# A change to a kernel

A Trainium2 kernel in Tile. Each change is traced through the code before it is run; then its result is given, and at the end why.

## The reference

~~~python
import numpy as np
import jax
import jax.numpy as jnp
def _softmax(x, axis=-1):
    return jax.nn.softmax(x, axis=axis)
def _gelu(x):
    return jax.nn.gelu(x, approximate=True)
def _silu(x):
    return jax.nn.silu(x)
def _sigmoid(x):
    return jax.nn.sigmoid(x)
def _layernorm(x, axis=-1, eps=1e-05):
    m = jnp.mean(x, axis=axis, keepdims=True)
    v = jnp.var(x, axis=axis, keepdims=True)
    return (x - m) / jnp.sqrt(v + eps)
def _scatter_add(tgt, idx, src, axis=0):
    return tgt.at[idx].add(src)
def _segment_sum(src, seg, n):
    return jax.ops.segment_sum(src, seg, n)
kernel_name = 'mk_gnn_resnorm_d2_gnn_r16_6e7d3a'
def setup_inputs(seed: int=0):
    np.random.seed(seed)
    _w = jnp.asarray
    def _rec_inputs():
        import jax
        import jax.numpy as jnp
        _gk = jax.random.key(seed)
        x = -0.0006008 + 1.001 * jax.random.normal(jax.random.fold_in(_gk, 1), (6250, 256), jnp.float32)
        src = jax.random.randint(jax.random.fold_in(_gk, 2), (100000,), 0, 6250, jnp.int32)
        dst = jnp.minimum((6250 * jax.random.uniform(jax.random.fold_in(_gk, 3), (100000,)) ** 2.0).astype(jnp.int32), 99999)
        _o = jnp.argsort(dst, stable=True)
        src = src[_o]
        dst = dst[_o]
        edge_attr_64 = -9.77346e-05 + 0.999888 * jax.random.normal(jax.random.fold_in(_gk, 12), (100000, 64), jnp.float32)
        return (x, src, dst, edge_attr_64)
    x, src, dst, edge_attr_64 = _rec_inputs()
    def _L0_gnn_setup():
        import jax, jax.numpy as jnp
        import numpy as np
        N_NODES = 625
        N_EDGES = 20000
        D = 256
        key = jax.random.key(seed)
        k1, k2, k3, k4, k5 = jax.random.split(key, 5)
        x = jax.random.normal(k1, (N_NODES, D), dtype=jnp.float32)
        src = jax.random.randint(k2, (N_EDGES,), 0, N_NODES, dtype=jnp.int32)
        dst = jax.random.randint(k3, (N_EDGES,), 0, N_NODES, dtype=jnp.int32)
        s = 1.0 / np.sqrt(D)
        theta_w = jax.random.uniform(k4, (D, D), jnp.float32, -s, s)
        theta_b = jnp.zeros((D,), jnp.float32)
        phi_w = jax.random.uniform(k5, (D, D), jnp.float32, -s, s)
        phi_b = jnp.zeros((D,), jnp.float32)
        return {'x': x, 'src': src, 'dst': dst, 'theta_w': theta_w, 'theta_b': theta_b, 'phi_w': phi_w, 'phi_b': phi_b}
    _L0_gnn_all = _L0_gnn_setup()
    _L0_gnn_in = {k: v for k, v in _L0_gnn_all.items() if k in ('theta_w', 'theta_b', 'phi_w', 'phi_b')}
    del _L0_gnn_all
    def _L1_gnn_setup():
        import jax, jax.numpy as jnp
        import numpy as np
        N_NODES = 3125
        N_EDGES = 50000
        FEAT = 256
        EDIM = 64
        OUT = 256
        key = jax.random.key(seed)
        ks = jax.random.split(key, 12)
        s_in = 1.0 / np.sqrt(FEAT)
        s_u = 1.0 / np.sqrt(OUT + EDIM)
        s_ro = 1.0 / np.sqrt(OUT)
        return {'x': jax.random.normal(ks[0], (N_NODES, FEAT), jnp.float32), 'he': jax.random.normal(ks[1], (N_EDGES, EDIM), jnp.float32), 'src': jax.random.randint(ks[2], (N_EDGES,), 0, N_NODES, jnp.int32), 'dst': jax.random.randint(ks[3], (N_EDGES,), 0, N_NODES, jnp.int32), 'W_in': jax.random.normal(ks[4], (FEAT, OUT), jnp.float32) * s_in, 'b_in': jnp.zeros((OUT,), jnp.float32), 'W_u0': jax.random.normal(ks[5], (OUT + EDIM, OUT), jnp.float32) * s_u, 'b_u0': jnp.zeros((OUT,), jnp.float32), 'W_u1': jax.random.normal(ks[6], (OUT + EDIM, OUT), jnp.float32) * s_u, 'b_u1': jnp.zeros((OUT,), jnp.float32), 'W_ro': jax.random.normal(ks[7], (OUT, OUT), jnp.float32) * s_ro, 'b_ro': jnp.zeros((OUT,), jnp.float32)}
    _L1_gnn_all = _L1_gnn_setup()
    _L1_gnn_in = {k: v for k, v in _L1_gnn_all.items() if k in ('W_in', 'b_in', 'W_u0', 'b_u0', 'W_u1', 'b_u1', 'W_ro', 'b_ro')}
    del _L1_gnn_all
    return {'x': x, 'src': src, 'dst': dst, 'edge_attr_64': edge_attr_64, 'L0_gnn_theta_w': _L0_gnn_in['theta_w'], 'L0_gnn_theta_b': _L0_gnn_in['theta_b'], 'L0_gnn_phi_w': _L0_gnn_in['phi_w'], 'L0_gnn_phi_b': _L0_gnn_in['phi_b'], 'L1_gnn_W_in': _L1_gnn_in['W_in'], 'L1_gnn_b_in': _L1_gnn_in['b_in'], 'L1_gnn_W_u0': _L1_gnn_in['W_u0'], 'L1_gnn_b_u0': _L1_gnn_in['b_u0'], 'L1_gnn_W_u1': _L1_gnn_in['W_u1'], 'L1_gnn_b_u1': _L1_gnn_in['b_u1'], 'L1_gnn_W_ro': _L1_gnn_in['W_ro'], 'L1_gnn_b_ro': _L1_gnn_in['b_ro']}
def reference(x, src, dst, edge_attr_64, L0_gnn_theta_w, L0_gnn_theta_b, L0_gnn_phi_w, L0_gnn_phi_b, L1_gnn_W_in, L1_gnn_b_in, L1_gnn_W_u0, L1_gnn_b_u0, L1_gnn_W_u1, L1_gnn_b_u1, L1_gnn_W_ro, L1_gnn_b_ro):
    import jax
    import jax.numpy as jnp
    def _L0_gnn_ref(x, src, dst, theta_w, theta_b, phi_w, phi_b):
        import jax, jax.numpy as jnp
        import numpy as np
        N_NODES = 625
        N_EDGES = 20000
        D = 256
        x_src = x[src]
        x_dst = x[dst]
        theta_x = (x_dst - x_src) @ theta_w.T + theta_b
        phi_x = x_src @ phi_w.T + phi_b
        e = jax.nn.relu(theta_x + phi_x)
        out = jax.ops.segment_max(e, dst, num_segments=x.shape[0])
        return jnp.where(jnp.isfinite(out), out, 0.0)
    def _L1_gnn_ref(x, he, src, dst, W_in, b_in, W_u0, b_u0, W_u1, b_u1, W_ro, b_ro):
        import jax, jax.numpy as jnp
        import numpy as np
        N_NODES = 3125
        N_EDGES = 50000
        FEAT = 256
        EDIM = 64
        OUT = 256
        n = x.shape[0]
        hv = x @ W_in + b_in
        deg = jax.ops.segment_sum(jnp.ones_like(dst, jnp.float32), dst, num_segments=n)
        has_in = (deg > 0)[:, None]
        for W, b in ((W_u0, b_u0), (W_u1, b_u1)):
            m = jnp.concatenate([hv[src], he], axis=-1)
            m = jax.nn.relu(m @ W + b)
            msg = jax.ops.segment_max(m, dst, num_segments=n)
            hv = jnp.where(has_in, msg + hv, hv)
        return jax.nn.relu(hv @ W_ro + b_ro)
    x = _layernorm(x + _L0_gnn_ref(x, src, dst, L0_gnn_theta_w, L0_gnn_theta_b, L0_gnn_phi_w, L0_gnn_phi_b), axis=-1)
    x = _layernorm(x + _L1_gnn_ref(x, edge_attr_64, src, dst, L1_gnn_W_in, L1_gnn_b_in, L1_gnn_W_u0, L1_gnn_b_u0, L1_gnn_W_u1, L1_gnn_b_u1, L1_gnn_W_ro, L1_gnn_b_ro), axis=-1)
    return x
_drawn_inputs = setup_inputs
def setup_inputs(seed=0):
    import zlib
    import numpy as np
    out = dict(_drawn_inputs(seed))
    spreads = {'L0_gnn_theta_b': (0.0, 0.1),
     'L0_gnn_phi_b': (0.0, 0.1),
     'L1_gnn_b_in': (0.0, 0.1),
     'L1_gnn_b_u0': (0.0, 0.1),
     'L1_gnn_b_u1': (0.0, 0.338),
     'L1_gnn_b_ro': (0.0, 0.315)}
    factors = {}
    for name, (base, spread) in spreads.items():
        noise = np.random.default_rng([zlib.crc32(name.encode()), seed]).standard_normal(out[name].shape)
        drawn = base * np.exp(spread * noise) if base else spread * noise
        out[name] = jnp.asarray(drawn.astype(out[name].dtype))
    for name, factor in factors.items():
        out[name] = (out[name] * factor).astype(out[name].dtype)
    return out
~~~

## The kernel

This version passes the check below. Parts that the changes do not touch are left out, as marked.

~~~python
from contextlib import ExitStack
import concourse.bass as bass
import concourse.tile as tile
from concourse import mybir
from concourse._compat import with_exitstack
from concourse.ap import dram_disjoint_views
F32 = mybir.dt.float32
BF16 = mybir.dt.bfloat16
I32 = mybir.dt.int32
AF = mybir.ActivationFunctionType
OP = mybir.AluOpType
AX = mybir.AxisListType
PSUM = bass.MemoryType.PSUM
DRAM = bass.MemoryType.DRAM
P = 128
N = 6250
D = 256
DE = 64
E = 100000
NT = 49
K = 8
GE = P * K
NG = -(-E // GE)
EP = NG * GE
STEPS = EP // P
W = DE + 2
# ... lines 27 to 40 stand in the diff
        return max(b for b in range(NB) if P * FIRST[b] <= max(p, 0))
    return near(P * t, -SLACK), near(P * (t + 1), SLACK)
SPAN = [span(t) for t in range(NT)]
@with_exitstack
def any_order(
    ctx: ExitStack, tc: tile.TileContext, x, xT, src, dst, he, th_wT, th_b, ph_wT, ph_b,
    w_in, b_in, w_u0, b_u0, w_u1, b_u1, w_ro, b_ro, out,
):
    nc = tc.nc
    const = ctx.enter_context(tc.tile_pool(name="any_const", bufs=1))
    dram = ctx.enter_context(tc.tile_pool(name="any_dram", bufs=1, space=DRAM))
    psum = ctx.enter_context(tc.tile_pool(name="any_psum", bufs=2, space=PSUM))
    jmp = const.tile([P, P], I32)
    nc.gpsimd.iota(jmp, pattern=[[1, P]], base=0, channel_multiplier=-1)
    ident = const.tile([P, P], F32)
    nc.vector.tensor_scalar(ident, jmp, 0.0, None, OP.is_equal)
    below = const.tile([P, P], F32)
    nc.vector.tensor_scalar(below, jmp, 0.0, None, OP.is_lt)
    above = const.tile([P, P], F32)
    nc.vector.tensor_scalar(above, jmp, 0.0, None, OP.is_gt)
    part_i = const.tile([P, 1], I32)
    nc.gpsimd.iota(part_i, pattern=[[0, 1]], base=0, channel_multiplier=1)
    part = const.tile([P, 1], F32)
    nc.vector.tensor_copy(part, part_i)
    col_i = const.tile([P, P], I32)
    nc.gpsimd.iota(col_i, pattern=[[1, P]], base=0, channel_multiplier=0)
    col = const.tile([P, P], BF16)
    nc.vector.tensor_copy(col, col_i)
    ones = const.tile([P, NT], F32)
    nc.vector.memset(ones, 1.0)
    eps = const.tile([P, 1], F32)
    nc.vector.memset(eps, EPS)
    low = const.tile([P, D], F32)
    nc.vector.memset(low, -BIG)
    rows = nc.dram_tensor("any_rows", [EP, W], F32, kind="Internal").ap()
    ways = dram_disjoint_views(rows, K)
    S = dram.tile([EP, D], F32, name="S_any")
    table = [dram.tile([N, D], F32, name=f"any_table{r}") for r in range(3)]
# ... lines 79 to 81 left out
    has = const.tile([P, NT], F32)
    end_i = const.tile([P, NT], I32)
    car_i = const.tile([P, NT], I32)
    lim = const.tile([P, STEPS], F32)
    lim2 = const.tile([P, P], F32)
    order = const.tile([P, STEPS, 2], I32)
    def height(t):
        return min(P, N - t * P)
    def broadcast(v, name):
        t = const.tile([P, D], F32, name=name)
        nc.scalar.dma_start(t, v.partition_broadcast(P))
        return t
    def weight(w, name):
        t = const.tile([P, 2, D], F32, name=name)
        nc.scalar.dma_start(t, w.rearrange("(k p) f -> p k f", p=P))
        return t
    tb = broadcast(th_b, "tb")
    pb = broadcast(ph_b, "pb")
    nc.vector.tensor_add(tb, tb, pb)
    bin_sb = broadcast(b_in, "bin_sb")
    bu = [broadcast(b_u0, "bu0"), broadcast(b_u1, "bu1")]
    bro = broadcast(b_ro, "bro")
    win_sb = weight(w_in, "win_sb")
    wu = [weight(w_u0[:D, :], "wu0"), weight(w_u1[:D, :], "wu1")]
    wro_sb = weight(w_ro, "wro_sb")
    thph = const.tile([P, 2, 2, D], F32)
    nc.scalar.dma_start(thph[:, :, 1, :], th_wT.rearrange("(k p) f -> p k f", p=P))
    nc.scalar.dma_start(thph[:, :, 0, :], ph_wT.rearrange("(k p) f -> p k f", p=P))
    nc.vector.tensor_sub(thph[:, :, 0, :], thph[:, :, 0, :], thph[:, :, 1, :])
    whe = []
    for r, w in enumerate((w_u0, w_u1)):
        t = const.tile([P, 2, D], F32, name=f"whe{r}")
        nc.vector.memset(t, 0.0)
        for s in range(2):
            nc.scalar.dma_start(t[s * DE:(s + 1) * DE, s, :], w[D:, :])
        whe.append(t)
    with tc.tile_pool(name="any_sort1", bufs=1) as one, tc.tile_pool(name="any_sort", bufs=2) as pool:
        full = NG - 1
        rest = (E - full * GE) // K
        d_i = one.tile([P, NG, K], I32)
        s_i = one.tile([P, NG, K], I32)
        nc.vector.memset(d_i[:, full, :], PAD)
        nc.vector.memset(s_i[:, full, :], 0)
        for t, a in ((d_i, dst), (s_i, src)):
            nc.sync.dma_start(t[:, :full, :], a[:full * GE].rearrange("(g p j) -> p g j", p=P, j=K))
            nc.sync.dma_start(t[:rest, full, :], a[full * GE:].rearrange("(p j) -> p j", j=K))
        d_f = one.tile([P, NG * K], F32)
        nc.vector.tensor_copy(d_f, d_i.rearrange("p g j -> p (g j)"))
        bits = one.tile([P, NG * K], I32)
        lo = one.tile([P, NG * K], BF16)
        hi = one.tile([P, NG * K], BF16)
        nc.vector.tensor_scalar(bits, d_i.rearrange("p g j -> p (g j)"), P - 1, None, OP.bitwise_and)
        nc.vector.tensor_copy(lo, bits)
        nc.vector.tensor_scalar(bits, d_i.rearrange("p g j -> p (g j)"), 7, None, OP.arith_shift_right)
        nc.vector.tensor_copy(hi, bits)
        def one_hot(g):
            cut = slice(g * K, (g + 1) * K)
            ol = pool.tile([P, K, P], BF16, name="ol")
            nc.vector.tensor_tensor(ol, col.unsqueeze(1).to_broadcast([P, K, P]),
                                    lo[:, cut].unsqueeze(2).to_broadcast([P, K, P]), OP.is_equal)
            oh = pool.tile([P, K, NT], BF16, name="oh")
            nc.vector.tensor_tensor(oh, col[:, :NT].unsqueeze(1).to_broadcast([P, K, NT]),
                                    hi[:, cut].unsqueeze(2).to_broadcast([P, K, NT]), OP.is_equal)
            return ol, oh
        hist = psum.tile([P, 512], F32, tag="a", name="hist")
        for g in range(NG):
            ol, oh = one_hot(g)
            for j in range(K):
                nc.tensor.matmul(hist[:, :NT], ol[:, j, :], oh[:, j, :], start=(g == 0 and j == 0),
                                 stop=(g == NG - 1 and j == K - 1))
        cnt = one.tile([P, NT], F32)
        nc.vector.tensor_copy(cnt, hist[:, :NT])
        nc.vector.tensor_scalar(has, cnt, 0.0, None, OP.is_gt)
        incl = one.tile([P, NT], F32)
        nc.vector.tensor_tensor_scan(incl, ones, cnt, 0.0, OP.mult, OP.add)
        before = psum.tile([P, 512], F32, tag="a", name="before")
# ... lines 158 to 167 left out
        quot_i = one.tile([P, NT], I32)
        nc.vector.tensor_scalar(quot_i, end, 1.0 / STEPS, None, OP.mult)
# ... lines 170 to 173 left out
        nc.vector.scalar_tensor_tensor(over, owner, float(STEPS), end, OP.mult, OP.subtract)
# ... lines 175 to 186 left out
        for g in range(NG):
# ... lines 188 to 192 left out
            line = pool.tile([P, K, W], F32, name="line", bufs=4)
# ... lines 194 to 199 left out
            ol, oh = one_hot(g)
# ... lines 201 to 226 left out
            pos = pool.tile([P, K], I32, name="pos", bufs=4)
# ... lines 228 to 234 left out
        keep = one.tile([P, STEPS], F32)
# ... lines 236 to 250 left out
    node = ctx.enter_context(tc.tile_pool(name="any_node", bufs=1))
    x_sb = node.tile([P, NT, D], F32)
    h_sb = node.tile([P, NT, D], F32)
    early = ctx.enter_context(tc.tile_pool(name="any_early", bufs=1))
    for t in range(NT):
# ... lines 256 to 259 left out
        ps = psum.tile([P, 512], F32, tag="c", name="ps0", bufs=4)
# ... lines 261 to 267 left out
    work = ctx.enter_context(tc.tile_pool(name="any_work", bufs=2))
    def edges(r):
# ... lines 270 to 272 left out
        for c in range(STEPS // K):
            run = work.tile([P, K, D], F32, name="run", bufs=2)
            for j in range(K):
                s = c * K + j
                nc.gpsimd.indirect_dma_start(
                    out=run[:, j, :], out_offset=None, in_=table[r],
                    in_offset=bass.IndirectOffsetOnAxis(ap=order[:, s, 0:1], axis=0))
            if r > 0:
                hr = work.tile([P, K, DE], F32, name="hr", bufs=3)
                nc.scalar.dma_start(hr, R_v[:, c * K:(c + 1) * K, :DE])
                hp = psum.tile([P, 512], F32, tag="a", name="hp")
                for q in range(K // 2):
                    nc.tensor.transpose(hp[:, q * P:(q + 1) * P], hr[:, 2 * q:2 * q + 2, :].rearrange("p s f -> p (s f)"), ident)
                hT = work.tile([P, K // 2, P], F32, name="hT")
                nc.scalar.copy(hT.rearrange("p q e -> p (q e)"), hp)
                for q in range(K // 2):
                    ps = psum.tile([P, 512], F32, tag="c", name="psh", bufs=4)
                    nc.tensor.matmul(ps, hT[:, q, :], whe[r - 1].rearrange("p s f -> p (s f)"),
                                     start=True, stop=True)
                    two = run[:, 2 * q:2 * q + 2, :].rearrange("p s f -> p (s f)")
                    nc.vector.tensor_add(two, two, ps)
            for j in range(K):
                s = c * K + j
                if s:
                    nc.vector.scalar_tensor_tensor(run[:, j, :], prev, lim[:, s:s + 1], run[:, j, :],
# ... lines 298 to 300 left out
        lp = psum.tile([P, 512], F32, tag="b", name="lp")
        for k in range(2):
            nc.tensor.transpose(lp[:, k * P:(k + 1) * P], prev[:, k * P:(k + 1) * P], ident)
        cT = work.tile([P, 2, P], F32, name="cT")
        for k in range(2):
            nc.vector.tensor_tensor_scan(cT[:, k, :], lim2, lp[:, k * P:(k + 1) * P], -BIG, OP.min, OP.max)
        cp = psum.tile([P, 512], F32, tag="b", name="cp")
        for k in range(2):
            nc.tensor.transpose(cp[:, k * P:(k + 1) * P], cT[:, k, :], ident)
        cs = work.tile([P, D], F32, name="cs")
        nc.vector.tensor_copy(cs, cp[:, :D])
        nc.sync.dma_start(carry[r][:P, :], cs)
    def best(r, t, n):
        m = work.tile([P, D], F32, name="m", bufs=3)
        nc.gpsimd.indirect_dma_start(out=m[:n], out_offset=None, in_=S,
                                     in_offset=bass.IndirectOffsetOnAxis(ap=end_i[:n, t:t + 1], axis=0))
        v = work.tile([P, D], F32, name="v", bufs=3)
# ... lines 318 to 321 left out
    def norm(dest, a, n):
        st = work.tile([P, nc.vector.BN_STATS_DIM], F32, name="st")
        nc.vector.bn_stats(st[:n], a)
        mv = work.tile([P, nc.vector.BN_AGGR_DIM], F32, name="mv")
        nc.vector.bn_aggr(mv[:n], st[:n])
        sd = work.tile([P, 1], F32, name="sd")
        nc.scalar.activation(sd[:n], mv[:n, 1:2], AF.Sqrt, bias=eps[:n])
        rs = work.tile([P, 1], F32, name="rs")
        nc.vector.reciprocal(rs[:n], sd[:n])
        nc.vector.tensor_scalar(dest, a, mv[:n, 0:1], rs[:n], OP.subtract, OP.mult)
    def project(a, n, w):
        tp = psum.tile([P, 512], F32, tag="b", name="tp")
        for k in range(2):
            nc.tensor.transpose(tp[:, k * P:k * P + n], a[:, k * P:(k + 1) * P], ident[:n, :n])
        aT = work.tile([P, 2, P], F32, name="aT", bufs=3)
        nc.scalar.copy(aT[:, :, :n], tp[:, :2 * P].rearrange("p (k e) -> p k e", k=2)[:, :, :n])
        ps = psum.tile([P, 512], F32, tag="c", name="psp", bufs=4)
        for k in range(2):
            nc.tensor.matmul(ps[:n, :D], aT[:, k, :n], w[:, k, :], start=(k == 0), stop=(k == 1))
        return ps[:n, :D]
    def to_table(r, t, n):
        ps = project(h_sb[:n, t, :], n, wu[r - 1])
        g1 = work.tile([P, D], F32, name="g", bufs=3)
        nc.vector.tensor_add(g1[:n], ps, bu[r - 1][:n])
        nc.scalar.dma_start(table[r][t * P:t * P + n, :], g1[:n])
    edges(0)
    for t in range(NT):
        n = height(t)
        m = best(0, t, n)
        nc.vector.tensor_add(m[:n], m[:n], h_sb[:n, t, :])
        nc.vector.tensor_scalar(m[:n], m[:n], 0.0, has[:n, t:t + 1], OP.max, OP.mult)
        nc.vector.tensor_add(m[:n], m[:n], x_sb[:n, t, :])
        norm(x_sb[:n, t, :], m[:n], n)
        ps = project(x_sb[:n, t, :], n, win_sb)
        nc.vector.tensor_add(h_sb[:n, t, :], ps, bin_sb[:n])
        to_table(1, t, n)
    for r in (1, 2):
        edges(r)
        for t in range(NT):
            n = height(t)
            m = best(r, t, n)
            nc.vector.tensor_scalar(m[:n], m[:n], 0.0, has[:n, t:t + 1], OP.max, OP.mult)
            nc.vector.tensor_add(h_sb[:n, t, :], h_sb[:n, t, :], m[:n])
            if r == 1:
                to_table(2, t, n)
            else:
                ps = project(h_sb[:n, t, :], n, wro_sb)
                o = work.tile([P, D], F32, name="g", bufs=3)
                nc.vector.tensor_add(o[:n], ps, bro[:n])
                nc.vector.scalar_tensor_tensor(o[:n], o[:n], 0.0, x_sb[:n, t, :], OP.max, OP.add)
                y = work.tile([P, D], F32, name="y")
                norm(y[:n], o[:n], n)
                nc.sync.dma_start(out[t * P:t * P + n, :], y[:n])
@with_exitstack
def gnn_kernel(
    ctx: ExitStack, tc: tile.TileContext, x, xT, src, dst, he, th_wT, th_b, ph_wT, ph_b,
    w_in, b_in, w_u0, b_u0, w_u1, b_u1, w_ro, b_ro, pos, heT, xTn, xn, w_inT, out,
):
    nc = tc.nc
    const = ctx.enter_context(tc.tile_pool(name="const", bufs=1))
    dram = ctx.enter_context(tc.tile_pool(name="dram", bufs=1, space=DRAM))
    table = [dram.tile([ROWS, D], F32, name=f"table{r}") for r in range(3)]
    jmp = const.tile([P, P], I32)
    nc.gpsimd.iota(jmp, pattern=[[1, P]], base=0, channel_multiplier=-1)
    ident = const.tile([P, P], F32)
    nc.vector.tensor_scalar(ident, jmp, 0.0, None, OP.is_equal)
    above = const.tile([P, P], F32)
    nc.vector.tensor_scalar(above, jmp, 0.0, None, OP.is_gt)
    every = const.tile([P, P], F32)
    nc.vector.memset(every, 1.0)
    col_i = const.tile([P, P], I32)
    nc.gpsimd.iota(col_i, pattern=[[1, P]], base=0, channel_multiplier=0)
    col = const.tile([P, P], BF16)
    nc.vector.tensor_copy(col, col_i)
    col_f = const.tile([P, P], F32)
    nc.vector.tensor_copy(col_f, col_i)
    floor = const.tile([1, NB], F32)
    nc.vector.memset(floor, 0.0)
    ceil = const.tile([1, NB], F32)
    nc.vector.memset(ceil, float(PAD))
    for b in range(1, NB):
        done = [t for t in range(NT) if SPAN[t][1] < b]
        ahead = [t for t in range(NT) if SPAN[t][0] >= b]
        if done:
            nc.vector.memset(floor[:, b:b + 1], float(P * (done[-1] + 1)))
        if ahead:
# ... lines 408 to 439 stand in the diff
            out_of = pro.tile([1, 2, NB], F32, name="out_of", bufs=1)
            nc.vector.tensor_tensor(out_of[:, 0, :], fd[0:1, :], floor, OP.is_lt)
            nc.vector.tensor_tensor(out_of[:, 1, :], fd[0:1, :], ceil, OP.is_gt)
            bad = pro.tile([1, 1], F32, name="bad", bufs=1)
            nc.vector.tensor_reduce(bad, out_of.rearrange("p a b -> p (a b)"), AX.X, OP.max)
            nc.vector.tensor_max(downs[0:1, :], downs[0:1, :], bad)
# ... lines 446 to 452 stand in the diff
                "p (b s) -> p b s", s=BLOCKS[0]), AX.X, OP.min)
# ... lines 454 to 465 stand in the diff
                w = min(2, PART - i)
                ps = pps.tile([P, 512], F32, name="ps0")
                for q in range(w):
                    for k in range(2):
# ... lines 470 to 479 stand in the diff
        any_order(tc, x, xT, src, dst, he, th_wT, th_b, ph_wT, ph_b, w_in, b_in, w_u0, b_u0, w_u1, b_u1,
                  w_ro, b_ro, out)
    with cmp.Else():
        in_order(tc, locals())
@with_exitstack
def in_order(ctx: ExitStack, tc: tile.TileContext, g):
    nc = tc.nc
    table, ident, above, every, col, col_f = (g[n] for n in ("table", "ident", "above", "every", "col", "col_f"))
    whole, lim, lo, hi, s_s, fd, pd, ld, nd = (g[n] for n in ("whole", "lim", "lo", "hi", "s_s", "fd", "pd", "ld", "nd"))
    heT, xTn, xn, out = (g[n] for n in ("heT", "xTn", "xn", "out"))
    ctx.enter_context(tc.manual_schedule())
# ... lines 491 to 497 stand in the diff
    end_i = one.tile([P, NT], I32, name="end_i")
    eps = one.tile([P, 1], F32, name="eps")
    nc.vector.memset(eps, EPS)
    ones = one.tile([P, NT], F32, name="ones")
    nc.vector.memset(ones, 1.0)
    def weight(w, name):
        t = one.tile([P, 2, D], F32, name=name)
        nc.scalar.dma_start(t, w.rearrange("(k p) f -> p k f", p=P))
        return t
    def line(v, name):
        t = one.tile([1, D], F32, name=name)
        nc.scalar.dma_start(t, v.rearrange("(o f) -> o f", o=1))
        return t
    th = weight(g["th_wT"], "th")
    tb, pb = line(g["th_b"], "tb"), line(g["ph_b"], "pb")
    wcat = one.tile([P, 2, 2 * D], F32, name="wcat")
# ... lines 514 to 524 stand in the diff
    bro = line(g["b_ro"], "bro")
    whe = []
    for r, w in enumerate((g["w_u0"], g["w_u1"])):
        t = one.tile([P, 2, D], F32, name=f"whe{r}")
        nc.vector.memset(t, 0.0)
        for s in range(2):
            nc.scalar.dma_start(t[s * DE:(s + 1) * DE, s, :], w[D:, :])
        whe.append(t)
    link = one.tile([P, NB], F32, name="link")
    nc.vector.tensor_scalar(link, whole, 2.0 * BIG, -BIG, OP.mult, OP.add)
# ... lines 535 to 537 left out
    nid = one.tile([P, NB], F32, name="nid")
    def lanes():
        goes = one.tile([P, NB], F32, name="goes")
        nc.vector.tensor_tensor(goes, ld, nd, OP.is_equal)
        nc.vector.tensor_mul(goes, goes, whole)
        nc.vector.tensor_scalar(goes, goes, -1.0, 1.0, OP.mult, OP.add)
        cross = one.tile([P, NB], F32, name="cross")
        nc.vector.tensor_tensor(cross, fd, pd, OP.is_equal)
        nc.vector.tensor_mul(goes, goes, cross)
        nc.vector.scalar_tensor_tensor(nid, fd, 1.0, goes, OP.add, OP.mult)
        nc.vector.tensor_scalar(nid, nid, -1.0, None, OP.add)
    def fuse(i):
        ps = psum.tile([P, 512], F32, tag="pr", name="fuse_p")
        for k in range(2):
# ... lines 552 to 574 stand in the diff
        nc.vector.tensor_copy(cnt, hist[:, :NT])
        ps = psum.tile([P, 512], F32, tag="pr", name="sums")
        nc.tensor.matmul(ps[:, :NT], above, cnt, start=True, stop=True)
        nc.tensor.matmul(ps[:, 64:64 + NT], every, cnt, start=True, stop=True)
        sums.append(ps)
        nc.vector.tensor_scalar(has, cnt, 0.0, None, OP.is_gt)
    def ends_b():
        lower, total = sums[0][:, :NT], sums[0][:, 64:64 + NT]
        nc.vector.tensor_tensor_scan(incl, ones, total, 0.0, OP.mult, OP.add)
# ... lines 584 to 588 left out
    def stats(a, name):
        st = work.tile([P, nc.vector.BN_STATS_DIM], F32, name="st")
        nc.vector.bn_stats(st, a)
        mv = work.tile([P, nc.vector.BN_AGGR_DIM], F32, name="mv", bufs=4)
        nc.vector.bn_aggr(mv, st)
        sd = work.tile([P, 1], F32, name="sd", bufs=4)
        nc.scalar.activation(sd, mv[:, 1:2], AF.Sqrt, bias=eps)
        return mv, sd
    def norm(dest, a, mv, sd):
        nc.vector.reciprocal(sd, sd)
        nc.vector.tensor_scalar(dest, a, mv[:, 0:1], sd, OP.subtract, OP.mult)
    def turned(a):
        tp = psum.tile([P, 512], F32, tag="tp", name="tp")
        for k in range(2):
            nc.tensor.transpose(tp[:, k * P:(k + 1) * P], a[:, k * P:(k + 1) * P], ident)
        aT = work.tile([P, 2, P], F32, name="aT")
        nc.scalar.copy(aT.rearrange("p k e -> p (k e)"), tp[:, :2 * P])
        return aT
# ... lines 607 to 614 stand in the diff
        def at(slot, f, *a):
            tasks.setdefault(slot, []).append((f, a))
        S_w, S_r = S[r]
        carried_in = []
        pending = []
        def sources(s):
            if s % K == 0:
                runs[s // K] = work.tile([P, K, D], F32, name="run", bufs=4)
            nc.gpsimd.indirect_dma_start(
# ... lines 624 to 630 stand in the diff
            hp[i] = psum.tile([P, 512], F32, tag="he", name="hp", bufs=3)
            if r > 0:
                nc.tensor.matmul(hp[i], hT[c][:, q, :], whe[r - 1].rearrange("p s f -> p (s f)"), start=True, stop=False)
            nc.tensor.matmul(hp[i], ident, runs[c][:, 2 * q:2 * q + 2, :].rearrange("p s f -> p (s f)"),
                             start=(r == 0), stop=True)
        def over_lanes(b, last):
            lp = psum.tile([P, 512], F32, tag="tp", name="lp")
            nc.tensor.transpose(lp[:, 2 * P:3 * P], link[:, b:b + 1].to_broadcast([P, P]), ident)
            lim2 = work.tile([P, P], F32, name="lim2")
            nc.scalar.copy(lim2, lp[:, 2 * P:3 * P])
            for k in range(2):
                nc.tensor.transpose(lp[:, k * P:(k + 1) * P], last[:, k * P:(k + 1) * P], ident)
            to, of = cT[b % 2], cT[(b + 1) % 2]
            def scan():
                for k in range(2):
                    nc.vector.tensor_tensor_scan(to[:, k, 1:], lim2, lp[:, k * P:(k + 1) * P],
                                                 of[:, k, P:] if b else 0.0, OP.min, OP.max)
                if b:
                    nc.scalar.copy(to[:, :, 0:1], of[:, :, P:])
                else:
                    nc.vector.memset(to[:, :, 0:1], 0.0)
            def back():
                cp = psum.tile([P, 512], F32, tag="tp", name="cp")
                for k in range(2):
                    nc.tensor.transpose(cp[:, k * P:(k + 1) * P], to[:, k, :P], ident)
                carried_in.append(b)
                nc.scalar.copy(cs[:, b % KEPT, :D], cp[:, :D])
            at(FIRST[b] + BLOCKS[b], scan)
            at(FIRST[b] + BLOCKS[b] + 1, back)
        def node(t, g, b):
# ... lines 661 to 663 left out
            def rows():
                o["m"] = work.tile([P, D], F32, name="m", bufs=7)
                i = nc.gpsimd.indirect_dma_start(
                    out=o["m"], out_offset=None, in_=S_r[:P * (FIRST[SPAN[t][1]] + BLOCKS[SPAN[t][1]]), :],
                    in_offset=bass.IndirectOffsetOnAxis(ap=end_i[:, t:t + 1], axis=0))
                for w in pending:
                    tc.add_manual_dep(i.ins, w.ins.name, mybir.DependencyInfo(
                        mybir.DependencyClass.Sync, mybir.DependencyReason.DATA), reason="rows of S")
                pending.clear()
            def picks():
                o["pick"] = []
                for blk in range(SPAN[t][0], SPAN[t][1] + 1):
                    p = work.tile([P, P], F32, name="pick", bufs=4)
                    nc.vector.tensor_scalar(p, col_f, nid[:, blk:blk + 1], float(-P * t), OP.subtract, OP.is_equal)
                    o["pick"].append((blk, p))
            def carried():
                assert max(carried_in) - SPAN[t][0] < KEPT
                o["v"] = psum.tile([P, 512], F32, tag="v", name="v", bufs=1)
# ... lines 682 to 698 stand in the diff
            def first_d():
                o["mv"] = stats(o["m"], "m")
            def first_e():
# ... lines 702 to 713 stand in the diff
            def next_b():
                nc.vector.tensor_add(h_sb[:, t, :], h_sb[:, t, :], o["m"])
                o["aT"] = turned(h_sb[:, t, :])
            def next_c():
                o["ps"] = times(o["aT"], wu1 if r == 1 else wro, bu1 if r == 1 else bro, D)
# ... lines 719 to 746 stand in the diff
            at(8, lanes)
            for i in range(2):
                at(10 + i, fuse, i)
            at(12, fuse_b)
            for i in range(NT // PART):
                at(14 + 8 * i, lambda i=i: nc.sync.dma_start(x_sb[:, i * PART:(i + 1) * PART, :],
                                                             xn[:, i * PART:(i + 1) * PART, :]))
            for c in range(NG):
                at(3 * c + 4, count, c)
            begin = 3 * NG + 6
            at(begin - 2, ends_a)
            at(begin - 1, ends_b)
        gap = (4, 4, 6)[r]
# ... lines 760 to 772 stand in the diff
            c, j = divmod(s, K)
            if r > 0:
                if s == 0:
                    for i in range(4):
                        features(i)
                elif j == 0 and c + 3 < NG:
# ... lines 779 to 785 stand in the diff
            if s > FIRST[blk]:
                nc.vector.scalar_tensor_tensor(cur, prev, lim[:, s:s + 1], row, OP.min, OP.max)
# ... lines 788 to 797 stand in the diff
            for f, a in tasks.pop(s, ()):
                f(*a)
        while tasks:
            for f, a in tasks.pop(min(tasks)):
                f(*a)
    for r in range(3):
        sweep(r)
def kernel(x, src, dst, edge_attr_64, L0_gnn_theta_w, L0_gnn_theta_b, L0_gnn_phi_w, L0_gnn_phi_b,
           L1_gnn_W_in, L1_gnn_b_in, L1_gnn_W_u0, L1_gnn_b_u0, L1_gnn_W_u1, L1_gnn_b_u1,
           L1_gnn_W_ro, L1_gnn_b_ro):
    import numpy as np
    import concourse.bacc as bacc
# ... lines 810 to 816 stand in the diff
    d, p, s = laid(dst, PAD), laid(dst, PAD, -1), laid(src, 0)
    flat = np.concatenate([b.reshape(-1) for b in d])
    nxt = np.concatenate([flat[1:], np.full(1, -1, flat.dtype)])
    edge = [np.stack([b[:, 0] for b in d], 1), np.stack([b[:, 0] for b in p], 1), np.stack([b[:, -1] for b in d], 1),
# ... lines 821 to 827 stand in the diff
        ("theta_wT", np.asarray(L0_gnn_theta_w).T), ("theta_b", L0_gnn_theta_b),
        ("phi_wT", np.asarray(L0_gnn_phi_w).T), ("phi_b", L0_gnn_phi_b),
        ("W_in", L1_gnn_W_in), ("b_in", L1_gnn_b_in), ("W_u0", L1_gnn_W_u0), ("b_u0", L1_gnn_b_u0),
        ("W_u1", L1_gnn_W_u1), ("b_u1", L1_gnn_b_u1), ("W_ro", L1_gnn_W_ro), ("b_ro", L1_gnn_b_ro),
        ("pos", pos), ("heT", heT), ("xTn", xn.T.reshape(2, P, ROWS).transpose(1, 0, 2)),
        ("xn", xn.reshape(NT, P, D).transpose(1, 0, 2)), ("W_inT", np.asarray(L1_gnn_W_in).T),
    ]
    nc = bacc.Bacc("TRN2", target_bir_lowering=False, num_devices=1)
    arrays, args = {}, []
    for name, a in given:
        a = np.ascontiguousarray(a)
        arrays[f"in_{name}"] = a
        args.append(nc.dram_tensor(f"in_{name}", a.shape, mybir.dt.from_np(a.dtype), kind="ExternalInput").ap())
    args.append(nc.dram_tensor("out", (N, D), F32, kind="ExternalOutput").ap())
# ... lines 842 to 845 left out
~~~

## The check

Each version is built for the chip and then run in the instruction-level simulator with its race detector on. The run must end, and the outputs must be finite and agree with the reference within bounds. A version can fail by a data race, a semaphore race, a deadlock, NaN or inf, wrong values, a read of memory that it has not written, or a refusal by the build. The simulator fills memory that was never written with NaN and refuses most reads of bytes that still belong to an earlier tile. Tile gives a tile its slot at its first write; tiles of one tag take their slots in the order in which the code first writes them, while other ready work may be reordered; a deadlock over slots is found when the kernel is built.

## Change 1, to the kernel above

~~~diff
--- before.py
+++ after.py
@@ -27,14 +27,16 @@
 PAD = P * NT - 1
 BIG = 1.7e38
 EPS = 1e-5
-BLOCKS = [56] * 12 + [48, 32, 16, 16]
+BLOCKS = [56] * 12 + [48, 32, 16, 8, 6]
 NB = len(BLOCKS)
+FS = sum(BLOCKS)
+FE = P * FS
 FIRST = [sum(BLOCKS[:b]) for b in range(NB)]
 PART = 7
 ROWS = P * NT
 AHEAD = 2 * K
 KEPT = 7
-SLACK = 950
+SLACK = 600
 def span(t):
     def near(n, off):
         p = E * (min(n, N) / N) ** 0.5 + off
@@ -408,32 +410,32 @@
             nc.vector.memset(ceil[:, b:b + 1], float(P * ahead[0] - 1))
     ends_sb = const.tile([P, 4, NB], I32)
     fd, pd, ld, nd = (ends_sb[:, i, :] for i in range(4))
-    s_s = const.tile([P, STEPS], I32)
+    s_s = const.tile([P, FS], I32)
     whole = const.tile([P, NB], F32)
-    lim = const.tile([P, STEPS], F32)
+    lim = const.tile([P, FS], F32)
     breaks = const.tile([P, 1], I32)
-    lo = const.tile([P, STEPS], BF16)
-    hi = const.tile([P, STEPS], BF16)
+    lo = const.tile([P, FS], F32)
+    hi = const.tile([P, FS], BF16)
     with tc.manual_schedule(), tc.tile_pool(name="pro", bufs=2) as pro, \
             tc.tile_pool(name="pro_ps", bufs=4, space=PSUM) as pps:
         wd = pro.tile([P, 2, D], F32, name="wd", bufs=1)
         wt = pro.tile([P, 2, D], F32, name="wt", bufs=1)
-        nc.scalar.dma_start(wd, ph_wT.rearrange("(k p) f -> p k f", p=P))
+        nc.sync.dma_start(wd, ph_wT.rearrange("(k p) f -> p k f", p=P))
         nc.scalar.dma_start(wt, th_wT.rearrange("(k p) f -> p k f", p=P))
-        dp = pro.tile([P, 2 * STEPS], I32, name="dp", bufs=1)
-        d_s, p_s = dp[:, :STEPS], dp[:, STEPS:]
+        dp = pro.tile([P, 2 * FS], I32, name="dp", bufs=1)
+        d_s, p_s = dp[:, :FS], dp[:, FS:]
         parts = []
         for g in range(NT // PART):
             xg = pro.tile([P, 2, PART * P], F32, name="xg", bufs=NT // PART)
             nc.sync.dma_start(xg, xTn[:, :, g * PART * P:(g + 1) * PART * P])
             parts.append(xg)
             if g == 0:
-                nc.sync.dma_start(dp, pos[:, 4 * NB:4 * NB + 2 * STEPS])
+                nc.sync.dma_start(dp, pos[:, 4 * NB:4 * NB + 2 * FS])
                 nc.sync.dma_start(ends_sb.rearrange("p a b -> p (a b)"), pos[:, :4 * NB])
-        nc.sync.dma_start(s_s, pos[:, 4 * NB + 2 * STEPS:])
+        nc.sync.dma_start(s_s, pos[:, 4 * NB + 2 * FS:])
         nc.vector.tensor_sub(wd, wd, wt)
         def check():
-            down = pro.tile([P, STEPS], F32, name="down", bufs=1)
+            down = pro.tile([P, FS], F32, name="down", bufs=1)
             nc.vector.tensor_tensor(down, p_s, d_s, OP.is_gt)
             downs = pro.tile([P, 1], F32, name="downs", bufs=1)
             nc.vector.tensor_reduce(downs, down, AX.X, OP.max)
@@ -446,7 +448,7 @@
             breaks_p = pps.tile([P, 512], F32, name="breaks_p", bufs=1)
             nc.tensor.matmul(breaks_p[:, :1], every, downs, start=True, stop=True)
             nc.vector.tensor_copy(breaks, breaks_p[:, :1])
-            keep = pro.tile([P, STEPS], F32, name="down", bufs=1)
+            keep = pro.tile([P, FS], F32, name="down", bufs=1)
             nc.vector.tensor_tensor(keep, p_s, d_s, OP.is_equal)
             alike = BLOCKS.count(BLOCKS[0])
             nc.vector.tensor_reduce(whole[:, :alike], keep[:, :alike * BLOCKS[0]].rearrange(
@@ -454,12 +456,11 @@
             for b in range(alike, NB):
                 nc.vector.tensor_reduce(whole[:, b:b + 1], keep[:, FIRST[b]:FIRST[b] + BLOCKS[b]], AX.X, OP.min)
             nc.vector.tensor_scalar(lim, keep, 2.0 * BIG, -BIG, OP.mult, OP.add)
-            bits = pro.tile([P, STEPS], I32, name="bits", bufs=1)
+            bits = pro.tile([P, FS], I32, name="bits", bufs=1)
             nc.vector.tensor_scalar(bits, d_s, P - 1, None, OP.bitwise_and)
-            nc.vector.tensor_copy(lo, bits)
+            nc.vector.tensor_scalar(lo, bits, -1.0, None, OP.mult)
             nc.vector.tensor_scalar(bits, d_s, 7, None, OP.arith_shift_right)
             nc.vector.tensor_copy(hi, bits)
-        turn = 0
         for g, xg in enumerate(parts):
             g0 = pro.tile([P, PART, D], F32, name="g0", bufs=3)
             for i in range(0, PART, 2):
@@ -470,10 +471,9 @@
                         nc.tensor.matmul(ps[:, q * D:(q + 1) * D], xg[:, k, (i + q) * P:(i + q + 1) * P], wd[:, k, :],
                                          start=(k == 0), stop=(k == 1))
                 put = g0[:, i:i + w, :].rearrange("p a f -> p (a f)")
-                (nc.scalar.copy if turn % 2 else nc.vector.tensor_copy)(put, ps[:, :w * D])
-                turn += 1
+                nc.scalar.copy(put, ps[:, :w * D])
             nc.sync.dma_start(table[0][g * PART * P:(g + 1) * PART * P, :].rearrange("(a p) f -> p a f", p=P), g0)
-            if g == 2:
+            if g == 0:
                 check()
     bad = nc.values_load(breaks[0:1, 0:1], min_val=0, max_val=P)
     with tc.If(bad > 0) as cmp:
@@ -491,7 +491,7 @@
     one = ctx.enter_context(tc.tile_pool(name="one", bufs=1))
     work = ctx.enter_context(tc.tile_pool(name="work", bufs=2))
     psum = ctx.enter_context(tc.tile_pool(name="psum", bufs=2, space=PSUM))
-    S = [dram_disjoint_views(nc.dram_tensor(f"S{r}", [EP, D], F32, kind="Internal").ap(), 2) for r in range(3)]
+    S = [dram_disjoint_views(nc.dram_tensor(f"S{r}", [FE, D], F32, kind="Internal").ap(), 2) for r in range(3)]
     x_sb = one.tile([P, NT, D], F32, name="x_sb")
     h_sb = one.tile([P, NT, D], F32, name="h_sb")
     has = one.tile([P, NT], F32, name="has")
@@ -514,11 +514,9 @@
     nc.scalar.dma_start(wcat[:, :, :D], g["w_in"].rearrange("(k p) f -> p k f", p=P))
     winT = weight(g["w_inT"], "winT")
     wu0 = weight(g["w_u0"][:D, :], "wu0")
-    bcat = one.tile([1, 2 * D], F32, name="bcat")
-    nc.scalar.dma_start(bcat[:, :D], g["b_in"].rearrange("(o f) -> o f", o=1))
     binT = one.tile([P, 2], F32, name="binT")
     nc.scalar.dma_start(binT, g["b_in"].rearrange("(k p) -> p k", p=P))
-    bu0 = line(g["b_u0"], "bu0")
+    b2 = line(g["b_u0"], "b2")
     wu1 = weight(g["w_u1"][:D, :], "wu1")
     bu1 = line(g["b_u1"], "bu1")
     wro = weight(g["w_ro"], "wro")
@@ -552,23 +550,32 @@
             nc.tensor.matmul(ps[:, :D], winT[:, k, i * P:(i + 1) * P], wu0[:, k, :], start=(k == 0), stop=(k == 1))
         nc.scalar.copy(wcat[:, i, D:], ps[:, :D])
     def fuse_b():
-        ps = psum.tile([P, 512], F32, tag="pr", name="fuse_p")
-        for k in range(2):
-            nc.tensor.matmul(ps[:1, :D], binT[:, k:k + 1], wu0[:, k, :], start=(k == 0), stop=(k == 1))
-        nc.vector.tensor_add(bcat[:, D:], ps[:1, :D], bu0)
+        for b, w in ((b2, wu0), (bu1, wu1), (bro, wro)):
+            ps = psum.tile([P, 512], F32, tag="pr", name="fuse_p")
+            for k in range(2):
+                nc.tensor.matmul(ps[:1, :D], binT[:, k:k + 1], w[:, k, :], start=(k == 0), stop=(k == 1))
+            nc.vector.tensor_add(b, b, ps[:1, :D])
         nc.vector.tensor_add(tb, tb, pb)
     hist = psum.tile([P, 512], F32, tag="v", name="hist", bufs=1)
+    none = one.tile([P, NT], BF16, name="none")
+    nc.vector.memset(none, 0.0)
     def count(c):
-        cut = slice(c * K, (c + 1) * K)
-        ol = work.tile([P, K, P], BF16, name="ol", bufs=1)
-        nc.vector.tensor_tensor(ol, col.unsqueeze(1).to_broadcast([P, K, P]),
-                                lo[:, cut].unsqueeze(2).to_broadcast([P, K, P]), OP.is_equal)
+        k = min(K, FS - c * K)
+        b = max(i for i in range(NB) if FIRST[i] <= c * K)
+        tiles = [t for t in range(NT) if SPAN[t][0] <= b <= SPAN[t][1]]
+        t0, w = tiles[0], len(tiles)
+        off = work.tile([P, K, P], BF16, tag="pt", name="off", bufs=4)
+        for j in range(k):
+            nc.scalar.activation(off[:, j, :], col_f, AF.Abs, bias=lo[:, c * K + j:c * K + j + 1])
+        ol = work.tile([P, K, P], BF16, tag="pt", name="ol", bufs=4)
+        nc.scalar.activation(ol[:, :k, :], off[:, :k, :], AF.Relu, scale=-1.0, bias=every[:, 0:1])
         oh = work.tile([P, K, NT], BF16, name="oh", bufs=1)
-        nc.vector.tensor_tensor(oh, col[:, :NT].unsqueeze(1).to_broadcast([P, K, NT]),
-                                hi[:, cut].unsqueeze(2).to_broadcast([P, K, NT]), OP.is_equal)
-        for j in range(K):
-            nc.tensor.matmul(hist[:, :NT], ol[:, j, :], oh[:, j, :], start=(c == 0 and j == 0),
-                             stop=(c == NG - 1 and j == K - 1))
+        nc.vector.tensor_tensor(oh[:, :k, :w], col[:, t0:t0 + w].unsqueeze(1).to_broadcast([P, k, w]),
+                                hi[:, c * K:c * K + k].unsqueeze(2).to_broadcast([P, k, w]), OP.is_equal)
+        if c == 0:
+            nc.tensor.matmul(hist[:, :NT], ol[:, 0, :], none, start=True, stop=False)
+        for j in range(k):
+            nc.tensor.matmul(hist[:, t0:t0 + w], ol[:, j, :], oh[:, j, :w], start=False, stop=(c == NG - 1 and j == k - 1))
     cnt, incl, end = (one.tile([P, NT], F32, name=n) for n in ("cnt", "incl", "end"))
     sums = []
     def ends_a():
@@ -607,8 +614,9 @@
     def times(aT, w, b, n, tag="pr"):
         ps = psum.tile([P, 512], F32, tag=tag, name="prod", bufs=3 if tag == "he" else 2)
         for k in range(2):
-            nc.tensor.matmul(ps[:, :n], aT[:, k, :], w[:, k, :], start=(k == 0), stop=False)
-        nc.tensor.matmul(ps[:, :n], every[0:1, :], b, start=False, stop=True)
+            nc.tensor.matmul(ps[:, :n], aT[:, k, :], w[:, k, :], start=(k == 0), stop=(k == 1 and b is None))
+        if b is not None:
+            nc.tensor.matmul(ps[:, :n], every[0:1, :], b, start=False, stop=True)
         return ps
     def sweep(r):
         tasks = {}
@@ -624,7 +632,7 @@
                 out=runs[s // K][:, s % K, :], out_offset=None, in_=table[r],
                 in_offset=bass.IndirectOffsetOnAxis(ap=s_s[:, s:s + 1], axis=0))
         def features(c):
-            hT[c] = work.tile([P, K // 2, P], F32, name="hT", bufs=4)
+            hT[c] = work.tile([P, K // 2, P], F32, tag="pt", name="hT", bufs=4)
             nc.scalar.dma_start(hT[c].rearrange("p q e -> p (q e)"), heT[c])
         def pair(i):
             c, q = divmod(i, K // 2)
@@ -682,17 +690,19 @@
                 for blk, p in o["pick"]:
                     nc.tensor.matmul(o["v"][:, :N1], p, cs[:, blk % KEPT, :N1], start=(blk == SPAN[t][0]),
                                      stop=(blk == SPAN[t][1]))
-                if r == 0:
-                    o["h"] = times(o["xT"], th, tb, D, tag="he")
             def x_in():
                 o["xT"] = work.tile([P, 2, P], F32, name="xT", bufs=3)
                 nc.sync.dma_start(o["xT"], xTn[:, :, t * P:(t + 1) * P])
+            def theta():
+                o["h"] = times(o["xT"], th, tb, D, tag="he")
+            def theta_out():
+                nc.scalar.copy(h_sb[:, t, :], o["h"][:, :D])
             def first_a():
                 no = work.tile([P, 1], F32, name="no")
                 nc.vector.tensor_scalar(no, o["v"][:, D:D + 1], -1.0, BIG, OP.add, OP.mult)
                 nc.vector.scalar_tensor_tensor(o["m"], o["v"][:, :D], no, o["m"], OP.add, OP.max)
             def first_b():
-                nc.vector.tensor_add(o["m"], o["m"], o["h"][:, :D])
+                nc.vector.tensor_add(o["m"], o["m"], h_sb[:, t, :])
                 nc.scalar.activation(o["m"], o["m"], AF.Relu, scale=has[:, t:t + 1])
             def first_c():
                 nc.vector.tensor_add(o["m"], o["m"], x_sb[:, t, :])
@@ -702,12 +712,15 @@
                 norm(x_sb[:, t, :], o["m"], *o["mv"])
                 o["aT"] = turned(x_sb[:, t, :])
             def first_f():
-                o["ps"] = times(o["aT"], wcat, bcat, 2 * D)
+                o["g"] = times(o["aT"], wcat[:, :, D:], b2, D)
             def first_g():
+                o["ps"] = times(o["aT"], wcat[:, :, :D], None, D)
+            def first_h():
                 new = work.tile([P, D], F32, name="new", bufs=3)
-                nc.scalar.copy(new, o["ps"][:, D:])
+                nc.scalar.copy(new, o["g"][:, :D])
+                nc.scalar.dma_start(table[1][t * P:(t + 1) * P, :], new)
+            def first_i():
                 nc.scalar.copy(h_sb[:, t, :], o["ps"][:, :D])
-                nc.sync.dma_start(table[1][t * P:(t + 1) * P, :], new)
             def next_a():
                 nc.vector.tensor_max(o["m"], o["m"], o["v"][:, :D])
                 nc.scalar.activation(o["m"], o["m"], AF.Relu, scale=has[:, t:t + 1])
@@ -719,28 +732,31 @@
             def next_d():
                 new = work.tile([P, D], F32, name="new", bufs=3)
                 nc.scalar.copy(new, o["ps"][:, :D])
-                nc.sync.dma_start(table[2][t * P:(t + 1) * P, :], new)
+                nc.scalar.dma_start(table[2][t * P:(t + 1) * P, :], new)
             def last_d():
                 nc.vector.scalar_tensor_tensor(o["m"], o["ps"][:, :D], 0.0, x_sb[:, t, :], OP.max, OP.add)
             def last_e():
                 o["mv"] = stats(o["m"], "m")
             def last_f():
-                y = work.tile([P, D], F32, name="new", bufs=3)
-                norm(y, o["m"], *o["mv"])
-                nc.sync.dma_start(out[t * P:t * P + n, :], y[:n])
+                o["y"] = work.tile([P, D], F32, name="new", bufs=3)
+                norm(o["y"], o["m"], *o["mv"])
+            def last_g():
+                nc.scalar.dma_start(out[t * P:t * P + n, :], o["y"][:n])
             at(g, rows)
             if r == 0:
-                at(b - 12, x_in)
+                at(8 * t + 8, x_in)
+                at(8 * t + 20, theta)
+                at(8 * t + 21, theta_out)
             at(b - 3, picks)
             at(b - 2, carried)
             if r == 0:
                 for i, f in ((0, first_a), (1, first_b), (3, first_c), (4, first_d), (6, first_e), (7, first_f),
-                             (9, first_g)):
+                             (8, first_g), (9, first_h), (10, first_i)):
                     at(b + i, f)
             else:
                 for i, f in ((0, next_a), (2, next_b), (3, next_c)):
                     at(b + i, f)
-                for i, f in ((5, next_d),) if r == 1 else ((5, last_d), (6, last_e), (8, last_f)):
+                for i, f in ((5, next_d),) if r == 1 else ((5, last_d), (6, last_e), (8, last_f), (9, last_g)):
                     at(b + i, f)
         begin = 0
         if r == 0:
@@ -760,13 +776,13 @@
         b = 0
         for t in range(NT):
             e = max(FIRST[SPAN[t][1]] + BLOCKS[SPAN[t][1]], begin)
-            b = max(b + (gap if b < STEPS else 3), e + 4, min(e + AHEAD + 4, STEPS + 4))
+            b = max(b + (gap if b < FS else 3), e + 4, min(e + AHEAD + 4, FS + 4))
             node(t, max(e, b - AHEAD - 4), b)
         runs, hT, hp = {}, {}, {}
         prev = None
         blk = 0
-        for s in range(-AHEAD, STEPS):
-            if s + AHEAD < STEPS:
+        for s in range(-AHEAD, FS):
+            if s + AHEAD < FS:
                 sources(s + AHEAD)
             if s < 0:
                 continue
@@ -779,7 +795,7 @@
                     features(c + 3)
             if s == 0:
                 pair(0)
-            if s % 2 == 0 and s + 2 < STEPS:
+            if s % 2 == 0 and s + 2 < FS:
                 pair(s // 2 + 1)
             cur = runs[c][:, j, :]
             row = hp[s // 2][:, (s % 2) * D:(s % 2 + 1) * D]
@@ -788,10 +804,11 @@
             else:
                 nc.vector.tensor_copy(cur, row)
             prev = cur
-            if j == K - 1:
-                size = BLOCKS[blk]
-                to = S_w[P * FIRST[blk]:P * (FIRST[blk] + size), :].rearrange("(p s) f -> p s f", p=P)
-                pending.append(nc.sync.dma_start(to[:, s - FIRST[blk] - j:s - FIRST[blk] + 1, :], runs.pop(c)))
+            if j == K - 1 or s >= FS - 4 and s % 2:
+                k = 2 if s > FS - 4 else j + 1
+                to = S_w[P * FIRST[blk]:P * (FIRST[blk] + BLOCKS[blk]), :].rearrange("(p s) f -> p s f", p=P)
+                at_ = s + 1 - k - FIRST[blk]
+                pending.append(nc.sync.dma_start(to[:, at_:at_ + k, :], runs[c][:, j + 1 - k:j + 1, :]))
             if s == FIRST[blk] + BLOCKS[blk] - 1:
                 over_lanes(blk, prev)
                 blk += 1
@@ -810,7 +827,7 @@
     from concourse.bass_utils import run_bass_kernel_spmd
     def laid(a, pad, first=None):
         a = np.asarray(a)
-        a = np.concatenate([a, np.full((EP - E,) + a.shape[1:], pad, a.dtype)])
+        a = np.concatenate([a, np.full((FE - E,) + a.shape[1:], pad, a.dtype)])
         if first is not None:
             a = np.concatenate([np.full(1, first, a.dtype), a[:-1]])
         return [a[P * f:P * (f + n)].reshape((P, n) + a.shape[1:]) for f, n in zip(FIRST, BLOCKS)]
@@ -821,7 +838,8 @@
             np.stack([nxt[P * f:P * (f + n)].reshape(P, n)[:, -1] for f, n in zip(FIRST, BLOCKS)], 1)]
     pos = np.concatenate(edge + [np.concatenate(a, 1) for a in (d, p, s)], 1).astype(np.int32)
     heT = np.concatenate(laid(edge_attr_64, 0), 1)
-    heT = heT.reshape(P, STEPS // K, K // 2, 2 * DE).transpose(1, 3, 2, 0).reshape(STEPS // K, P, K // 2 * P)
+    heT = np.pad(heT, ((0, 0), (0, NG * K - FS), (0, 0)))
+    heT = heT.reshape(P, NG, K // 2, 2 * DE).transpose(1, 3, 2, 0).reshape(NG, P, K // 2 * P)
     xn = np.concatenate([np.asarray(x), np.zeros((ROWS - N, D), np.float32)])
     given = [
         ("x", x), ("xT", np.asarray(x).T), ("src", src), ("dst", dst), ("he", edge_attr_64),
~~~

### Trace

1. The hunks, in order.
- `BLOCKS` ends 8, 6: `NB` = 17, `FS` = 672+48+32+16+8+6 = 782, `FE` = 100096; `SLACK` 600 narrows `SPAN`.
- `s_s`, `lim`, `lo`, `hi`, `dp`, `down`, `keep`, `bits` become `FS` wide; `lo` is F32; `wd` loads on `nc.sync`.
- `lo` = −bits; all `g0` copies on ScalarE; `check()` at `g == 0`.
- `S{r}` has `FE` rows.
- `bcat` goes; `b2`, `bu1`, `bro` each receive `b_in @ W`.
- `count`: one-hot by Abs and Relu, tag "pt" (bufs 4), window `t0:t0+w` of `hist`, zeroing matmul on `none`.
- `times` accepts `b is None`; `hT` joins "pt".
- `theta`, `theta_out` write `h_sb` early; `first_f` to `first_i` split the product over tag "pr"; stores move to ScalarE's queue; `last_g`.
- Sweep bounds use `FS`; the tail stores of `S` are split; the host pads to `FE` and `heT` to `NG*K`.

2. Does sorted input still take `in_order`? A tile boundary n sits at edge count E·sqrt(n/N), binomial with deviation at most sqrt(100000/4) ≈ 158. `SLACK` 600 is 3.8 deviations. If exceeded, `bad > 0` selects `any_order`, which still uses `STEPS` and is untouched.

3. Tail of the sweep. `FIRST[15]` = 768, `FIRST[16]` = 776; `NG` = 98, chunk 97 holds s = 776..781, k = 6. The condition `j == K - 1 or s >= FS - 4 and s % 2`, with FS−4 = 778:
- s = 775: j = 7, k = 8, `at_` = 0, block 15 complete.
- s = 777: 777 < 778, no store. s = 778: even, no store.
- s = 779: j = 3, `s > FS - 4` true, k = 2, `at_` = 780−2−776 = 2, rows 2:4 from `runs[c][:, 2:4]`.
- s = 781: j = 5, k = 2, `at_` = 4, rows 4:6.

Steps 0 and 1 of block 16 (s = 776, 777) are never stored. Rows `99328 + 6p` and `99328 + 6p + 1` of `S_w` stay unwritten for every p. In the earlier version 784 steps divided by 8 and every chunk was stored whole.

4. Are those rows read? `rows()` gathers `S_r[:P * (FIRST[..] + BLOCKS[..])]` at `end_i[:, t]`. The layout `(p s) f -> p s f` makes the row of `S` equal to the sorted edge position, so a node's running maximum within its lane lies at its last edge. The lines that finish `end_i` (584 to 588) are left out; the printed scan `incl` over `total` and `lower` give cumulative counts. Block 16 covers positions 99328..100095, real edges up to 99999: 672 edges. Degree near n = 6250 is E/(2·sqrt(nN)) = 8, so about 84 nodes (6166..6249, all in tile 48, since 6144 maps to position about 99150) end there. An end position falls on step 0 or 1 with chance 1/3: about 28 nodes gather unwritten rows. `SPAN[48][1]` = 16, so the gather view spans all 100096 rows and the index is in bounds. The rows gathered for `o["m"]` are NaN in sweep 0, and likewise for `S1`, `S2`.

5. Does the NaN survive? `first_a` computes `max(v + no, m)` with `OP.add, OP.max`. Whether the max passes or drops a NaN, the Trainium skill does not say. If it passes, NaN flows through `first_b`, `stats`, `turned`, `times` into `table[1]` and `out`. If it drops, `m` becomes `v + no` with `no` = −BIG where no carry exists, Relu gives 0, and the values are finite but wrong. The NaN already stands in the unwritten rows of `S0` that the gather reads either way.

6. Is anything met earlier, at build? Slots for r = 0: `begin` = 300. `theta` for t is at 8t+20, at most 404; `first_b` at b+1. For t = 0, b ≥ 304. Tiles with e = `begin`: b grows by 4 from 320, so b+1 ≈ 321+4t against 8t+21, larger for t < 75. `theta_out` precedes `first_b` for all 49 tiles, and `first_i` overwrites `h_sb` after that read.

7. Tag "he" (bufs 3): `pair(s//2+1)` at even s holds `hp[s/2]` and `hp[s/2+1]`; `theta` at even slot 8t+20 takes the third, and `theta_out` at the next slot reads it before `pair` at s+2 asks again, by which time `hp[s/2]` is also read. `xT` (bufs 3): written 8t+8, read 8t+20, two live. Tag "pr" (bufs 2): `g` lives b+7..b+9, `ps` b+8..b+10; with the smallest gap 3 the next `g` at b+10 reuses the slot freed at b+9, the next `ps` at b+11 the one freed at b+10. No cycle appears. `theta` at slot 20 follows `fuse_b` at 12, so `tb` holds both biases.

8. PSUM banks: "pr" 2, "tp" 2, "he" 3, "v" 1 = 8, unchanged. `hist` is released by `ends_a` at 298, before any `carried` at b−2 ≥ 302. SBUF: "pt" is 4 × 2 KiB (`off` 8·128·2 bytes, `hT` 4·128·4 bytes), the size `hT` had; `ol` (2 KiB) and `bcat` go, `lo` grows 1.5 KiB. Net shrinkage.

9. `count`: `Abs(col_f + lo)` with `lo` = −(dst & 127) is an integer ≤ 127, exact in bf16; `Relu(1 − off)` is the one-hot. Chunks never straddle blocks, since every block but the last is a multiple of 8. For c = 97, k = 6 and only `[:, :k]` is written and read. The `none` matmul with `start=True` writes zeros over `hist[:, :NT]` and sets the bits; the Trainium skill, "PSUM — Partial Sum Buffer", states that a matmul without the first flag adds where the bit is set, so the windows accumulate. Pad edges (dst 6271, tile 48) lie in block 16, inside its window.

10. Bias algebra: `h_sb` now omits `b_in`; `b2` = `b_u0 + b_in@wu0`, and `bu1`, `bro` gain `b_in@W`, which restores each product. `fuse_b` takes three "pr" tiles, each read at once. `pair(390)` reads `runs[97][:, 4:6]`, gathered by `sources(780)` and `sources(781)`. `heT` is padded to 784 steps, matching `features(97)`. These close.

11. Weighing. The build shows no refusal or slot cycle. The certain fault is the pair of unstored steps 776 and 777, gathered for about 28 nodes of tile 48 in sweep 0, independent of schedule. `S0` is a plain DRAM tensor, never written there, so the simulator supplies NaN rather than refusing stale tile bytes. The forecast is NaN on the way; a report as an unwritten read, or wrong finite values if the max drops NaN, rank below.

Verdict before the run: it produces NaN or inf (chance of passing: 3 in 100).

### Result

The version produced NaN or inf.

~~~text
NonfiniteError: S0 has 7680 nan elements, 23.4375% of the runs that the gather moves
~~~

## Trying a fix

Step 3 found it: steps 776 and 777 of `S0` are never stored, and step 4 gathers them. The 7680 NaN elements are 30 rows of `D` = 256; 30 of 128 is 23.4375%. Starting the odd-step stores one step earlier supplies the rows for all three sweeps.

~~~diff
--- before.py
+++ after.py
@@ -805,5 +805,5 @@
                 nc.vector.tensor_copy(cur, row)
             prev = cur
-            if j == K - 1 or s >= FS - 4 and s % 2:
+            if j == K - 1 or s >= FS - 5 and s % 2:
                 k = 2 if s > FS - 4 else j + 1
                 to = S_w[P * FIRST[blk]:P * (FIRST[blk] + BLOCKS[blk]), :].rearrange("(p s) f -> p s f", p=P)
~~~

With `FS - 5` = 777, step 777 has j = 1, so k = 2 and `at_` = 0; steps 779 and 781 then store 2:4 and 4:6, and block 16 is complete. The store reads columns 0:2, which no later step of the chunk writes, and joins `pending` before the last gathers. The remaining risk is a fault that the NaN hid, in the new count or the bias algebra; both close by hand, so a pass is likely. Chance of passing: 88 in 100.

The patched version passed the check.

The run confirms that storing steps 776 and 777 cures the fault with no extra order; the patched version was not run on a chip. "Starting the odd-step stores one step earlier" is loose: the threshold drops by one, but the first odd-step store moves from 779 to 777. The narrower `SLACK`, the new `count` and the bias algebra passed only together, so none is proven alone. Nothing of the change is given up, and the printed code shows no other place to mend.

## Why change 1 failed

The rule is coverage: the stores of a block must cover each row that a later gather can index. `end_i` indexes single edge positions, and any real edge may be the last of its node, so no row of block 16 that can hold such an edge may be skipped. In the original kernel 784 steps made 98 whole chunks, each stored at `j == K - 1`, and no tail clause was needed.

A chip would gather whatever those DRAM rows held and could lose these nodes' maxima (not run).

The trace in hindsight. Step 3 decided it by running the tail stores for s = 775..781. Step 4 rested on the left-out lines that finish `end_i`, and its "about 28 nodes" was an estimate; the message gives 30 rows. The result shows that the build accepted the change and that the unwritten rows are reported at the gather. Step 5's doubt, whether `OP.max` passes a NaN, did not matter and remains open. The patched version passed, which bears out that the slot, bank and bias arguments of steps 6 to 10 hid no second fault from this check.

To carry over. When a loop bound stops being a multiple of the chunk size and the tail gets its own stores, list each store's offset and width for the last chunk and confirm that they cover every row a later gather can index.
